# Schedule of the embedding-row gathers on the GpSimd queue across the chunks of a batch tile

A Trainium2 kernel in raw Bass, reviewed for correctness before it was run.

## The reference

~~~python
import numpy as np
import jax
import jax.numpy as jnp
def _softmax(x, axis=-1):
    return jax.nn.softmax(x, axis=axis)
def _gelu(x):
    return jax.nn.gelu(x, approximate=True)
def _silu(x):
    return jax.nn.silu(x)
def _sigmoid(x):
    return jax.nn.sigmoid(x)
def _layernorm(x, axis=-1, eps=1e-05):
    m = jnp.mean(x, axis=axis, keepdims=True)
    v = jnp.var(x, axis=axis, keepdims=True)
    return (x - m) / jnp.sqrt(v + eps)
def _scatter_add(tgt, idx, src, axis=0):
    return tgt.at[idx].add(src)
def _segment_sum(src, seg, n):
    return jax.ops.segment_sum(src, seg, n)
kernel_name = 'mk_dlrm_tower_d1_rec_r8_3f83d3'
def setup_inputs(seed: int=0):
    np.random.seed(seed)
    _w = jnp.asarray
    def _rec_inputs():
        import jax
        import jax.numpy as jnp
        _tk = jax.random.key(seed)
        dense_ctx = jax.random.normal(jax.random.fold_in(_tk, 190), (1024, 16), jnp.float32)
        ids = jnp.stack([jax.random.randint(jax.random.fold_in(_tk, 200 + f), (1024,), 0, v, jnp.int32) for f, v in enumerate([12500, 125000, 125000, 1250, 1250, 125000, 1000, 1250, 12500, 12500, 12500, 1000, 1250, 1250, 1250, 12500, 1000, 1000, 1250, 1000, 1000, 1000, 1000, 1250, 12500, 1250, 1250, 12500, 1250, 1250, 1000, 1000])], axis=1)
        tbl_0 = 0.05 * jax.random.normal(jax.random.fold_in(_tk, 500 + 0), (12500, 64), jnp.float32)
        tbl_1 = 0.05 * jax.random.normal(jax.random.fold_in(_tk, 500 + 1), (125000, 64), jnp.float32)
        tbl_2 = 0.05 * jax.random.normal(jax.random.fold_in(_tk, 500 + 2), (125000, 64), jnp.float32)
        tbl_3 = 0.05 * jax.random.normal(jax.random.fold_in(_tk, 500 + 3), (1250, 64), jnp.float32)
        tbl_4 = 0.05 * jax.random.normal(jax.random.fold_in(_tk, 500 + 4), (1250, 64), jnp.float32)
        tbl_5 = 0.05 * jax.random.normal(jax.random.fold_in(_tk, 500 + 5), (125000, 64), jnp.float32)
        tbl_6 = 0.05 * jax.random.normal(jax.random.fold_in(_tk, 500 + 6), (1000, 64), jnp.float32)
        tbl_7 = 0.05 * jax.random.normal(jax.random.fold_in(_tk, 500 + 7), (1250, 64), jnp.float32)
        tbl_8 = 0.05 * jax.random.normal(jax.random.fold_in(_tk, 500 + 8), (12500, 64), jnp.float32)
        tbl_9 = 0.05 * jax.random.normal(jax.random.fold_in(_tk, 500 + 9), (12500, 64), jnp.float32)
        tbl_10 = 0.05 * jax.random.normal(jax.random.fold_in(_tk, 500 + 10), (12500, 64), jnp.float32)
        tbl_11 = 0.05 * jax.random.normal(jax.random.fold_in(_tk, 500 + 11), (1000, 64), jnp.float32)
        tbl_12 = 0.05 * jax.random.normal(jax.random.fold_in(_tk, 500 + 12), (1250, 64), jnp.float32)
        tbl_13 = 0.05 * jax.random.normal(jax.random.fold_in(_tk, 500 + 13), (1250, 64), jnp.float32)
        tbl_14 = 0.05 * jax.random.normal(jax.random.fold_in(_tk, 500 + 14), (1250, 64), jnp.float32)
        tbl_15 = 0.05 * jax.random.normal(jax.random.fold_in(_tk, 500 + 15), (12500, 64), jnp.float32)
        tbl_16 = 0.05 * jax.random.normal(jax.random.fold_in(_tk, 500 + 16), (1000, 64), jnp.float32)
        tbl_17 = 0.05 * jax.random.normal(jax.random.fold_in(_tk, 500 + 17), (1000, 64), jnp.float32)
        tbl_18 = 0.05 * jax.random.normal(jax.random.fold_in(_tk, 500 + 18), (1250, 64), jnp.float32)
        tbl_19 = 0.05 * jax.random.normal(jax.random.fold_in(_tk, 500 + 19), (1000, 64), jnp.float32)
        tbl_20 = 0.05 * jax.random.normal(jax.random.fold_in(_tk, 500 + 20), (1000, 64), jnp.float32)
        tbl_21 = 0.05 * jax.random.normal(jax.random.fold_in(_tk, 500 + 21), (1000, 64), jnp.float32)
        tbl_22 = 0.05 * jax.random.normal(jax.random.fold_in(_tk, 500 + 22), (1000, 64), jnp.float32)
        tbl_23 = 0.05 * jax.random.normal(jax.random.fold_in(_tk, 500 + 23), (1250, 64), jnp.float32)
        tbl_24 = 0.05 * jax.random.normal(jax.random.fold_in(_tk, 500 + 24), (12500, 64), jnp.float32)
        tbl_25 = 0.05 * jax.random.normal(jax.random.fold_in(_tk, 500 + 25), (1250, 64), jnp.float32)
        tbl_26 = 0.05 * jax.random.normal(jax.random.fold_in(_tk, 500 + 26), (1250, 64), jnp.float32)
        tbl_27 = 0.05 * jax.random.normal(jax.random.fold_in(_tk, 500 + 27), (12500, 64), jnp.float32)
        tbl_28 = 0.05 * jax.random.normal(jax.random.fold_in(_tk, 500 + 28), (1250, 64), jnp.float32)
        tbl_29 = 0.05 * jax.random.normal(jax.random.fold_in(_tk, 500 + 29), (1250, 64), jnp.float32)
        tbl_30 = 0.05 * jax.random.normal(jax.random.fold_in(_tk, 500 + 30), (1000, 64), jnp.float32)
        tbl_31 = 0.05 * jax.random.normal(jax.random.fold_in(_tk, 500 + 31), (1000, 64), jnp.float32)
        _rk = jax.random.fold_in(_tk, 7)
        W_top1 = 0.0693375 * jax.random.normal(jax.random.fold_in(_tk, 801), (208, 512), jnp.float32)
        W_top2 = 0.0441942 * jax.random.normal(jax.random.fold_in(_tk, 802), (512, 256), jnp.float32)
        W_top3 = 0.0625 * jax.random.normal(jax.random.fold_in(_tk, 803), (256, 1), jnp.float32)
        b_top1 = jnp.zeros((512,), jnp.float32)
        b_top2 = jnp.zeros((256,), jnp.float32)
        return (dense_ctx, ids, tbl_0, tbl_1, tbl_2, tbl_3, tbl_4, tbl_5, tbl_6, tbl_7, tbl_8, tbl_9, tbl_10, tbl_11, tbl_12, tbl_13, tbl_14, tbl_15, tbl_16, tbl_17, tbl_18, tbl_19, tbl_20, tbl_21, tbl_22, tbl_23, tbl_24, tbl_25, tbl_26, tbl_27, tbl_28, tbl_29, tbl_30, tbl_31, W_top1, b_top1, W_top2, b_top2, W_top3)
    dense_ctx, ids, tbl_0, tbl_1, tbl_2, tbl_3, tbl_4, tbl_5, tbl_6, tbl_7, tbl_8, tbl_9, tbl_10, tbl_11, tbl_12, tbl_13, tbl_14, tbl_15, tbl_16, tbl_17, tbl_18, tbl_19, tbl_20, tbl_21, tbl_22, tbl_23, tbl_24, tbl_25, tbl_26, tbl_27, tbl_28, tbl_29, tbl_30, tbl_31, W_top1, b_top1, W_top2, b_top2, W_top3 = _rec_inputs()
    def _L0_rec_setup():
        import jax, jax.numpy as jnp
        import numpy as np
        F0 = 32
        D = 64
        B = 256
        def _cin_layer(h, h0, W, b):
            Hn = h.shape[1]
            Mn = h0.shape[1]
            Wr = W.reshape(W.shape[0], Hn, Mn)
            x = jnp.einsum('bhd,bmd,ohm->bod', h, h0, Wr) + b[None, :, None]
            return jax.nn.relu(x)
        key = jax.random.key(seed)
        k1, k2, k3 = jax.random.split(key, 3)
        inputs = jax.random.normal(k1, (B, F0, D), dtype=jnp.float32)
        W1 = jax.random.normal(k2, (128, F0 * F0), dtype=jnp.float32) * (1.0 / np.sqrt(F0 * F0))
        b1 = jnp.zeros((128,), dtype=jnp.float32)
        W2 = jax.random.normal(k3, (128, 64 * F0), dtype=jnp.float32) * (1.0 / np.sqrt(64 * F0))
        b2 = jnp.zeros((128,), dtype=jnp.float32)
        return {'inputs': inputs, 'W1': W1, 'b1': b1, 'W2': W2, 'b2': b2}
    _L0_rec_all = _L0_rec_setup()
    _L0_rec_in = {k: v for k, v in _L0_rec_all.items() if k in ('W1', 'b1', 'W2', 'b2')}
    del _L0_rec_all
    return {'dense_ctx': dense_ctx, 'ids': ids, 'tbl_0': tbl_0, 'tbl_1': tbl_1, 'tbl_2': tbl_2, 'tbl_3': tbl_3, 'tbl_4': tbl_4, 'tbl_5': tbl_5, 'tbl_6': tbl_6, 'tbl_7': tbl_7, 'tbl_8': tbl_8, 'tbl_9': tbl_9, 'tbl_10': tbl_10, 'tbl_11': tbl_11, 'tbl_12': tbl_12, 'tbl_13': tbl_13, 'tbl_14': tbl_14, 'tbl_15': tbl_15, 'tbl_16': tbl_16, 'tbl_17': tbl_17, 'tbl_18': tbl_18, 'tbl_19': tbl_19, 'tbl_20': tbl_20, 'tbl_21': tbl_21, 'tbl_22': tbl_22, 'tbl_23': tbl_23, 'tbl_24': tbl_24, 'tbl_25': tbl_25, 'tbl_26': tbl_26, 'tbl_27': tbl_27, 'tbl_28': tbl_28, 'tbl_29': tbl_29, 'tbl_30': tbl_30, 'tbl_31': tbl_31, 'W_top1': W_top1, 'b_top1': b_top1, 'W_top2': W_top2, 'b_top2': b_top2, 'W_top3': W_top3, 'L0_rec_W1': _L0_rec_in['W1'], 'L0_rec_b1': _L0_rec_in['b1'], 'L0_rec_W2': _L0_rec_in['W2'], 'L0_rec_b2': _L0_rec_in['b2']}
def reference(dense_ctx, ids, tbl_0, tbl_1, tbl_2, tbl_3, tbl_4, tbl_5, tbl_6, tbl_7, tbl_8, tbl_9, tbl_10, tbl_11, tbl_12, tbl_13, tbl_14, tbl_15, tbl_16, tbl_17, tbl_18, tbl_19, tbl_20, tbl_21, tbl_22, tbl_23, tbl_24, tbl_25, tbl_26, tbl_27, tbl_28, tbl_29, tbl_30, tbl_31, W_top1, b_top1, W_top2, b_top2, W_top3, L0_rec_W1, L0_rec_b1, L0_rec_W2, L0_rec_b2):
    import jax
    import jax.numpy as jnp
    def _L0_rec_ref(inputs, W1, b1, W2, b2):
        import jax, jax.numpy as jnp
        import numpy as np
        F0 = 32
        D = 64
        B = 256
        def _cin_layer(h, h0, W, b):
            Hn = h.shape[1]
            Mn = h0.shape[1]
            Wr = W.reshape(W.shape[0], Hn, Mn)
            x = jnp.einsum('bhd,bmd,ohm->bod', h, h0, Wr) + b[None, :, None]
            return jax.nn.relu(x)
        h0 = inputs
        x1 = _cin_layer(h0, h0, W1, b1)
        next_hidden = x1[:, :64]
        direct1 = x1[:, 64:]
        direct2 = _cin_layer(next_hidden, h0, W2, b2)
        result = jnp.concatenate([direct1, direct2], axis=1)
        return jnp.sum(result, axis=-1)
    e = jnp.stack([tbl_0[ids[:, 0]], tbl_1[ids[:, 1]], tbl_2[ids[:, 2]], tbl_3[ids[:, 3]], tbl_4[ids[:, 4]], tbl_5[ids[:, 5]], tbl_6[ids[:, 6]], tbl_7[ids[:, 7]], tbl_8[ids[:, 8]], tbl_9[ids[:, 9]], tbl_10[ids[:, 10]], tbl_11[ids[:, 11]], tbl_12[ids[:, 12]], tbl_13[ids[:, 13]], tbl_14[ids[:, 14]], tbl_15[ids[:, 15]], tbl_16[ids[:, 16]], tbl_17[ids[:, 17]], tbl_18[ids[:, 18]], tbl_19[ids[:, 19]], tbl_20[ids[:, 20]], tbl_21[ids[:, 21]], tbl_22[ids[:, 22]], tbl_23[ids[:, 23]], tbl_24[ids[:, 24]], tbl_25[ids[:, 25]], tbl_26[ids[:, 26]], tbl_27[ids[:, 27]], tbl_28[ids[:, 28]], tbl_29[ids[:, 29]], tbl_30[ids[:, 30]], tbl_31[ids[:, 31]]], axis=1)
    z = _L0_rec_ref(e, L0_rec_W1, L0_rec_b1, L0_rec_W2, L0_rec_b2)
    z = z.reshape(z.shape[0], -1)
    h = jnp.concatenate([z, dense_ctx], axis=1)
    h = jnp.maximum(h @ W_top1 + b_top1, 0.0)
    h = jnp.maximum(h @ W_top2 + b_top2, 0.0)
    y = h @ W_top3
    return y
_drawn_inputs = setup_inputs
def setup_inputs(seed=0):
    import zlib
    import numpy as np
    out = dict(_drawn_inputs(seed))
    spreads = {'b_top1': (0.0, 2.0),
     'b_top2': (0.0, 2.0),
     'L0_rec_b1': (0.0, 0.318),
     'L0_rec_b2': (0.0, 0.714)}
    factors = {'tbl_0': 8.0,
     'tbl_1': 8.0,
     'tbl_2': 8.0,
     'tbl_3': 8.0,
     'tbl_4': 8.0,
     'tbl_5': 8.0,
     'tbl_6': 8.0,
     'tbl_7': 8.0,
     'tbl_8': 8.0,
     'tbl_9': 8.0,
     'tbl_10': 8.0,
     'tbl_11': 8.0,
     'tbl_12': 8.0,
     'tbl_13': 8.0,
     'tbl_14': 8.0,
     'tbl_15': 8.0,
     'tbl_16': 8.0,
     'tbl_17': 8.0,
     'tbl_18': 8.0,
     'tbl_19': 8.0,
     'tbl_20': 8.0,
     'tbl_21': 8.0,
     'tbl_22': 8.0,
     'tbl_23': 8.0,
     'tbl_24': 8.0,
     'tbl_25': 8.0,
     'tbl_26': 8.0,
     'tbl_27': 8.0,
     'tbl_28': 8.0,
     'tbl_29': 8.0,
     'tbl_30': 8.0,
     'tbl_31': 8.0,
     'L0_rec_W1': 8.0,
     'L0_rec_W2': 8.0,
     'dense_ctx': 8.0}
    for name, (base, spread) in spreads.items():
        noise = np.random.default_rng([zlib.crc32(name.encode()), seed]).standard_normal(out[name].shape)
        drawn = base * np.exp(spread * noise) if base else spread * noise
        out[name] = jnp.asarray(drawn.astype(out[name].dtype))
    for name, factor in factors.items():
        out[name] = (out[name] * factor).astype(out[name].dtype)
    return out
~~~

## The kernel before

This version deadlocked:

~~~text
DeadlockException: Deadlock detected!
simulate(): machine quiescent with 11 timeline(s) still parked — deadlock:
  core 0 I-2534: parked on DeviceAcquire { device: Engine { engine: PE, component: WAIT_STAGE }, role: OTHER, parts: DeviceParts { mask: 65535, mode: 0 } }
  core 0 I-2534: parked on SemWait { wait: SyncWait { sync_type: semaphore, id: 123, ant_name: Some("s_high"), wait_mode: sem_ge_reg, wait_value: None, wait_reg: Some("PE_tmp_2531") }, receive_overhead_ns: 29 }
  core 0 I-2535: parked on DeviceAcquire { device: Engine { engine: PE, component: WAIT_STAGE }, role: OTHER, parts: DeviceParts { mask: 65535, mode: 0 } }
  core 0 I-2537: parked on DeviceAcquire { device: Engine { engine: PE, component: WAIT_STAGE }, role: OTHER, parts: DeviceParts { mask: 65535, mode: 0 } }
  core 0 I-2539: parked on DeviceAcquire { device: Engine { engine: PE, component: WAIT_STAGE }, role: OTHER, parts: DeviceParts { mask: 65535, mode: 0 } }
  core 0 I-3152: parked on SemWait { wait: SyncWait { sync_type: semaphore, id: 105, ant_name: Some("s_rows"), wait_mode: sem_ge_reg, wait_value: None, wait_reg: Some("Activation_tmp_3149") }, receive_overhead_ns: 4 }
  core 0 I-4090: parked on SemWait { wait: SyncWait { sync_type: semaphore, id: 111, ant_name: Some("s_hi"), wait_mode: sem_ge_reg, wait_value: None, wait_reg: Some("DVE_tmp_3651") }, receive_overhead_ns: 11 }
[cut]
~~~

~~~python
from contextlib import ExitStack
import concourse.bass as bass
from concourse import mybir
F32 = mybir.dt.float32
F32R = mybir.dt.float32r
BF16 = mybir.dt.bfloat16
I32 = mybir.dt.int32
U32 = mybir.dt.uint32
ALU = mybir.AluOpType
ACT = mybir.ActivationFunctionType
AX_X = mybir.AxisListType.X
P = 128
FIELDS = 32
D = 64
NB = 1024
TILES = NB // P
DD = 4
N = DD * P
PER_TILE = D // DD
CHUNKS = TILES * PER_TILE
HID = 64
CIN = 128
DENSE = 16
TOP1, TOP2 = 512, 256
PARTS = 3
YS, XS = 4, 4
BETA = (31, 30, 16, 13)
B16 = 2
SPLIT = XS - 1
WHOLE_RING = 8
RAW_RING = 6
PART_RING = 6
WHOLE = (YS - 1) + YS + 1
L1_AT, E_AT = YS - 1, 2 * YS - 1
PAIRS = YS * SPLIT
EMB_TILES = 2
MT1, MT2 = TOP1 // P, TOP2 // P
HALF = 512
def whole_before(c):
    return c * WHOLE + YS
def dlrm_tower(nc, dense, ids, tables, W_top1, b_top1, W_top2, b_top2, W_top3,
               W1a, W1b, b1, W2, b2, identity, select, out):
    with ExitStack() as ctx:
        def sb(name, shape, dt=F32):
            return ctx.enter_context(nc.sbuf_tensor(name, shape, dt))
        def sem(name):
            return ctx.enter_context(nc.semaphore(name))
        idx = sb("idx", [P, TILES, FIELDS], I32)
        idxs = sb("idxs", [P, FIELDS], I32)
        land = sb("land", [P, FIELDS, D])
        emb = sb("emb", [P, FIELDS, EMB_TILES * D])
        ident = sb("ident", [P, P])
        sel32 = sb("sel32", [PARTS * FIELDS, YS + 1, P])
        sel = sb("sel", [PARTS * FIELDS, YS + 1, P], BF16)
        identb = sb("identb", [P, P], BF16)
        w1t = sb("w1t", [P, YS + 1, CIN])
        w2t = sb("w2t", [P, YS * XS, CIN])
        w1s = sb("w1s", [P, YS, CIN])
        bias1 = sb("bias1", [P, 1])
        bias2 = sb("bias2", [P, 1])
        parts = sb("parts", [P, DD, PARTS, FIELDS], BF16)
        rest = sb("rest", [P, DD, FIELDS])
        stack = sb("stack", [PARTS * FIELDS, 2, N], BF16)
        bsb = sb("bsb", [P, 2, N])
        w2h = sb("w2h", [P, PAIRS, CIN], F32R)
        w2l = sb("w2l", [P, PAIRS, CIN], F32R)
        whole = sb("whole", [P, WHOLE_RING, N])
        raw = sb("raw", [P, RAW_RING, N])
        high = sb("high", [P, PART_RING, N], F32R)
        low = sb("low", [P, PART_RING, N], F32R)
        xr = sb("xr", [P, 2, XS, N])
        p16 = sb("p16", [P, N])
        d1 = sb("d1", [P, N])
        d2 = sb("d2", [P, N])
        z1 = sb("z1", [P, TILES * N])
        z2 = sb("z2", [P, TILES * N])
        za = sb("za", [P, NB])
        zb = sb("zb", [P, NB])
        wt1 = sb("wt1", [P, 2, TOP1])
        wt2 = sb("wt2", [P, MT1, TOP2])
        wt3 = sb("wt3", [P, MT2])
        bt1 = sb("bt1", [P, MT1])
        bt2 = sb("bt2", [P, MT2])
        ysb = sb("ysb", [1, NB])
        h1 = sb("h1", [P, MT1, HALF])
        h2 = sb("h2", [P, MT2, HALF])
        ybank = ctx.enter_context(nc.psum_tensor("ybank", [P, YS + 1, N], F32))
        misc = ctx.enter_context(nc.psum_tensor("misc", [P, N], F32))
        acc2 = ctx.enter_context(nc.psum_tensor("acc2", [P, 2, N], F32))
        misc_b = misc[:, :].bitcast(BF16)
        def ytile(j, parity):
            return ybank[:, YS if j == 0 and parity else j, :]
        s_idx = sem("s_idx")
        s_const = sem("s_const")
        s_w = sem("s_w")
        s_top = sem("s_top")
        s_gath = sem("s_gath")
        s_rows = sem("s_rows")
        s_idxs = sem("s_idxs")
        s_zero = sem("s_zero")
        s_cast = sem("s_cast")
        s_w1 = sem("s_w1")
        s_w2 = sem("s_w2")
        s_hi = sem("s_hi")
        s_rest = sem("s_rest")
        s_mid = sem("s_mid")
        s_parts = sem("s_parts")
        s_tp = sem("s_tp")
        s_stack = sem("s_stack")
        s_bgen = sem("s_bgen")
        s_b = sem("s_b")
        s_y = sem("s_y")
        s_whole = sem("s_whole")
        s_p16 = sem("s_p16")
        s_raw = sem("s_raw")
        s_high = sem("s_high")
        s_low = sem("s_low")
        s_wused = sem("s_wused")
        s_sum1 = sem("s_sum1")
        s_pused = sem("s_pused")
        s_x = sem("s_x")
        s_shuf = sem("s_shuf")
        s_d1 = sem("s_d1")
        s_d2 = sem("s_d2")
        s_z1 = sem("s_z1")
        s_z2 = sem("s_z2")
        s_zf = sem("s_zf")
        s_mm = sem("s_mm")
        s_act = sem("s_act")
        s_out = sem("s_out")
        block = ctx.enter_context(nc.Block())
        @block.sync
        def _(sp):
            sp.dma_start(idx[:, :, :], ids.rearrange("(t p) f -> p t f", p=P)).then_inc(s_idx, 16)
            sp.dma_start(ident[:, :], identity).then_inc(s_const, 16)
            sp.dma_start(sel32[:, :, :], select.rearrange("p (j n) -> p j n", n=P)).then_inc(s_const, 16)
            sp.dma_start(w1t[:, :, :], W1a.rearrange("p (t o) -> p t o", o=CIN)).then_inc(s_w, 16)
            sp.dma_start(w1s[:, :, :], W1b.rearrange("p (t o) -> p t o", o=CIN)).then_inc(s_w, 16)
            sp.dma_start(w2t[:, :, :], W2.rearrange("p (t o) -> p t o", o=CIN)).then_inc(s_w, 16)
            sp.dma_start(bias1[:, :], b1).then_inc(s_w, 16)
            sp.dma_start(bias2[:, :], b2).then_inc(s_w, 16)
            sp.wait_ge(s_zero, 3)
            z_rows = HID + CIN
            sp.dma_start(wt1[HID:P, 0, :], W_top1[0:HID, :]).then_inc(s_top, 16)
            sp.dma_start(wt1[:, 1, :], W_top1[HID:z_rows, :]).then_inc(s_top, 16)
            sp.dma_start(wt1[0:DENSE, 0, :], W_top1[z_rows:z_rows + DENSE, :]).then_inc(s_top, 16)
            sp.dma_start(wt2[:, :, :], W_top2.rearrange("(k p) n -> p k n", p=P)).then_inc(s_top, 16)
            sp.dma_start(wt3[:, :], W_top3).then_inc(s_top, 16)
            sp.dma_start(bt1[:, :], b_top1).then_inc(s_top, 16)
            sp.dma_start(bt2[:, :], b_top2).then_inc(s_top, 16)
            sp.dma_start(za[0:DENSE, :], dense).then_inc(s_top, 16)
            for t in range(EMB_TILES):
                sp.wait_ge(s_gath, 16 * FIELDS * (t + 1))
                sp.dma_start(emb[:, :, t * D:(t + 1) * D], land[:, :, :]).then_inc(s_rows, 16)
            with sp.Fori(EMB_TILES, TILES) as t:
                sp.wait_ge(s_gath, t * (16 * FIELDS) + 16 * FIELDS)
                sp.wait_ge(s_parts, t * PER_TILE - PER_TILE)
                sp.dma_start(emb[:, :, bass.ds(t % EMB_TILES * D, D)], land[:, :, :]).then_inc(s_rows, 16)
            sp.wait_ge(s_act, 2 * (MT1 + MT2 + 1))
            sp.dma_start(out.rearrange("b o -> o b"), ysb[0:1, :]).then_inc(s_out, 16)
            sp.wait_ge(s_out, 16)
        @block.gpsimd
        def _(pool):
            def gather(f):
                nc.gpsimd.indirect_dma_start(
                    land[:, f, :], None, tables[f],
                    bass.IndirectOffsetOnAxis(idxs[:, f:f + 1].bitcast(U32), 0)).then_inc(s_gath, 16)
            def next_rows(t):
                nc.gpsimd.tensor_copy(idxs[:, :], idx[:, t, :] if isinstance(t, int) else
                                      idx[:, bass.ds(t, 1), :].rearrange("p t f -> p (t f)")).then_inc(s_idxs, 1)
            def low_parts(c, k):
                for i in range(k, k + SPLIT):
                    pool.wait_ge(s_high, c * PAIRS + i + 1)
                    if not (isinstance(c, int) and c == 0 and i < PART_RING):
                        pool.wait_ge(s_pused, c * PAIRS + (i + 1 - PART_RING))
                    nc.gpsimd.tensor_tensor(low[:, i % PART_RING, :], raw[:, i % RAW_RING, :],
                                            high[:, i % PART_RING, :].bitcast(F32), ALU.subtract)\
                      .then_inc(s_low, 1)
            def iteration(c, fields):
                for g in range(YS):
                    if g == YS - 1:
                        for f in fields:
                            gather(f)
                    low_parts(c, g * SPLIT)
            pool.wait_ge(s_idx, 16)
            next_rows(0)
            pool.wait_ge(s_idxs, 1)
            for f in range(FIELDS):
                gather(f)
            each = FIELDS // PER_TILE
            pool.wait_ge(s_rows, 16)
            next_rows(1)
            pool.wait_ge(s_idxs, 2)
            for g in range(PER_TILE):
                iteration(g, range(g * each, (g + 1) * each))
            with pool.Fori(1, TILES - 1) as t:
                pool.wait_ge(s_rows, t * 16 + 16)
                next_rows(t + 1)
                pool.wait_ge(s_idxs, t + 2)
                for g in range(PER_TILE):
                    iteration(t * PER_TILE + g, range(g * each, (g + 1) * each))
            with pool.Fori(CHUNKS - PER_TILE, CHUNKS) as c:
                iteration(c, ())
        def transpose_parts(pe, c):
            pe.wait_ge(s_parts, c + 1)
            for dd in range(DD):
                last = nc.tensor.transpose(misc_b[0:PARTS * FIELDS, dd * P:(dd + 1) * P],
                                           parts[:, dd, :, :].rearrange("p k f -> p (k f)"), identb[:, :])
            last.then_inc(s_tp, 1)
        def make_y(j, parity):
            nc.tensor.matmul(ytile(j, parity), sel[:, j, :], stack[:, parity, :],
                             start=True, stop=True).then_inc(s_y, 1)
        def make_b(pe, c, parity):
            pe.wait_ge(s_stack, c + 1)
            nc.tensor.matmul(misc[:, :], sel[:, YS, :], stack[:, parity, :],
                             start=True, stop=True).then_inc(s_bgen, 1)
        def use_whole(pe, before, k, psum, weights, start, stop=False):
            pe.wait_ge(s_whole, before + k + 1)
            nc.tensor.matmul(psum, weights, whole[:, (k - L1_AT) % WHOLE_RING, :], start=start, stop=stop)\
              .then_inc(s_wused, 1)
        def layer1(pe, c, before, k):
            pe.wait_ge(s_b, c + 1)
            for j in range(YS):
                use_whole(pe, before, k + j, misc[:, :], w1t[:, j, :], start=(j == 0))
            pe.wait_ge(s_p16, c + 1)
            nc.tensor.matmul(misc[:, :], w1t[:, YS, :], p16[:, :], start=False, stop=True).then_inc(s_sum1, 1)
        def use_split(pe, c, k, j, a, psum, last=False):
            slot, tile = k % PART_RING, j * SPLIT + a - 1
            pe.wait_ge(s_high, c * PAIRS + k + 1)
            nc.tensor.matmul(psum, w2h[:, tile, :], high[:, slot, :], start=False, stop=False)
            nc.tensor.matmul(psum, w2l[:, tile, :], high[:, slot, :], start=False, stop=False)
            pe.wait_ge(s_low, c * PAIRS + k + 1)
            nc.tensor.matmul(psum, w2h[:, tile, :], low[:, slot, :], start=False, stop=last)\
              .then_inc(s_pused, 1)
        @block.tensor
        def _(pe):
            pe.wait_ge(s_const, 32)
            pe.wait_ge(s_w, 16 * 5)
            pe.wait_ge(s_w1, 2)
            pe.wait_ge(s_w2, 2)
            pe.wait_ge(s_cast, 2)
            transpose_parts(pe, 0)
            make_b(pe, 0, 0)
            for j in range(YS):
                make_y(j, 0)
            layer1(pe, 0, -L1_AT, L1_AT)
            pe.wait_ge(s_x, 2)
            pe.wait_ge(s_d1, 1)
            transpose_parts(pe, 1)
            def iteration(c, parity, last1=False, last2=False, start2=True):
                at = whole_before(c)
                sum2 = acc2[:, parity, :]
                if start2:
                    pe.wait_ge(s_d2, c - 1)
                for j in range(1, YS):
                    use_whole(pe, at, j - 1, sum2, w2t[:, j * XS, :], start=(j == 1))
                if not last1:
                    make_b(pe, c + 1, 1 - parity)
                    make_y(0, 1 - parity)
                for j in range(1, YS):
                    for a in range(1, XS):
                        if not last1 and a == XS - 1:
                            pe.wait_ge(s_raw, c * PAIRS + j * SPLIT)
                            make_y(j, 1 - parity)
                        use_split(pe, c, (j - 1) * SPLIT + a - 1, j, a, sum2)
                skip = 0 if last1 else YS
                if not last1:
                    layer1(pe, c + 1, at, L1_AT)
                use_whole(pe, at, L1_AT + skip, sum2, w2t[:, 0, :], start=False)
                for a in range(1, XS):
                    use_split(pe, c, (YS - 1) * SPLIT + a - 1, 0, a, sum2, last=(a == XS - 1))
                if not last2:
                    pe.wait_ge(s_x, 2 * c + 4)
                    pe.wait_ge(s_d1, c + 2)
                    transpose_parts(pe, c + 2)
            iteration(0, 0, start2=False)
            iteration(1, 1, start2=False)
            with pe.Fori(2, CHUNKS - 3, 2) as c:
                iteration(c, 0)
                iteration(c + 1, 1)
            iteration(CHUNKS - 2, 0, last2=True)
            iteration(CHUNKS - 1, 1, last1=True, last2=True)
            pe.wait_ge(s_top, 16 * 8)
            n = 0
            for half in range(NB // HALF):
                cols = slice(half * HALF, (half + 1) * HALF)
                pe.wait_ge(s_zf, 2 * (half + 1))
                for m in range(MT1):
                    if n >= YS:
                        pe.wait_ge(s_act, n - YS + 1)
                    for k, z in enumerate((za, zb)):
                        last = nc.tensor.matmul(ybank[:, n % YS, :], wt1[:, k, m * P:(m + 1) * P], z[:, cols],
                                                start=(k == 0), stop=(k == 1))
                    last.then_inc(s_mm, 1)
                    n += 1
                for m in range(MT2):
                    pe.wait_ge(s_act, n)
                    for k in range(MT1):
                        last = nc.tensor.matmul(ybank[:, n % YS, :], wt2[:, k, m * P:(m + 1) * P],
                                                h1[:, k, :], start=(k == 0), stop=(k == MT1 - 1))
                    last.then_inc(s_mm, 1)
                    n += 1
                pe.wait_ge(s_act, n)
                for k in range(MT2):
                    last = nc.tensor.matmul(ybank[0:1, n % YS, :], wt3[:, k:k + 1], h2[:, k, :],
                                            start=(k == 0), stop=(k == MT2 - 1))
                last.then_inc(s_mm, 1)
                n += 1
        def chunk_rows(c):
            return emb[:, :, bass.ds(c % (EMB_TILES * PER_TILE) * DD, DD)].rearrange("p f d -> p d f")
        def split_high(act, c):
            act.wait_ge(s_rows, c // PER_TILE * 16 + 16)
            act.wait_ge(s_tp, c)
            nc.scalar.copy(parts[:, :, 0, :], chunk_rows(c)).then_inc(s_hi, 1)
        def split_middle(act, c):
            act.wait_ge(s_rest, c + 1)
            nc.scalar.copy(parts[:, :, 1, :], rest[:, :, :]).then_inc(s_mid, 1)
        def copy_stack(act, c, parity):
            act.wait_ge(s_tp, c + 1)
            nc.scalar.copy(stack[:, parity, :], misc_b[0:PARTS * FIELDS, 0:N]).then_inc(s_stack, 1)
        def copy_b(act, c, parity):
            act.wait_ge(s_bgen, c + 1)
            nc.scalar.copy(bsb[:, parity, :], misc[:, :]).then_inc(s_b, 1)
        def high_parts(act, c, k):
            for i in range(k, k + SPLIT):
                act.wait_ge(s_raw, c * PAIRS + i + 1)
                if not (isinstance(c, int) and c == 0 and i < PART_RING):
                    act.wait_ge(s_pused, c * PAIRS + (i + 1 - PART_RING))
                nc.scalar.copy(high[:, i % PART_RING, :], raw[:, i % RAW_RING, :]).then_inc(s_high, 1)
        def relu1(act, c, parity, first=False):
            act.wait_ge(s_sum1, c + 1)
            for half in range(2):
                nc.scalar.activation(xr[half * HID:(half + 1) * HID, parity, 0, :], misc[0:HID, :], ACT.Relu,
                                     bias=bias1[0:HID, :]).then_inc(s_x, 1)
            if not first:
                act.wait_ge(s_z1, c)
            nc.scalar.activation(d1[HID:P, :], misc[HID:P, :], ACT.Relu, bias=bias1[HID:P, :]).then_inc(s_d1, 1)
        @block.scalar
        def _(act):
            act.wait_ge(s_const, 32)
            nc.scalar.copy(identb[:, :], ident[:, :]).then_inc(s_cast, 1)
            nc.scalar.copy(sel[:, :, :], sel32[:, :, :]).then_inc(s_cast, 1)
            act.wait_ge(s_w, 16 * 5)
            act.wait_ge(s_rows, 16)
            nc.scalar.copy(parts[:, :, 0, :], emb[:, :, 0:DD].rearrange("p f d -> p d f")).then_inc(s_hi, 1)
            split_middle(act, 0)
            copy_stack(act, 0, 0)
            copy_b(act, 0, 0)
            split_high(act, 1)
            split_middle(act, 1)
            relu1(act, 0, 0, first=True)
            def iteration(c, parity, last1=False, last2=False, first=False):
                if not last1:
                    copy_stack(act, c + 1, 1 - parity)
                high_parts(act, c, 0)
                if not last2:
                    split_high(act, c + 2)
                if not last1:
                    copy_b(act, c + 1, 1 - parity)
                high_parts(act, c, SPLIT)
                if not last2:
                    split_middle(act, c + 2)
                high_parts(act, c, 2 * SPLIT)
                high_parts(act, c, 3 * SPLIT)
                if not last1:
                    relu1(act, c + 1, 1 - parity)
                act.wait_ge(s_pused, c * PAIRS + PAIRS)
                if not first:
                    act.wait_ge(s_z2, c)
                nc.scalar.activation(d2[:, :], acc2[:, parity, :], ACT.Relu, bias=bias2[:, :]).then_inc(s_d2, 1)
            iteration(0, 0, first=True)
            iteration(1, 1)
            with act.Fori(2, CHUNKS - 3, 2) as c:
                iteration(c, 0)
                iteration(c + 1, 1)
            iteration(CHUNKS - 2, 0, last2=True)
            iteration(CHUNKS - 1, 1, last1=True, last2=True)
            act.wait_ge(s_top, 16 * 8)
            n = 0
            for half in range(NB // HALF):
                cols = slice(half * HALF, (half + 1) * HALF)
                for m in range(MT1):
                    act.wait_ge(s_mm, n + 1)
                    nc.scalar.activation(h1[:, m, :], ybank[:, n % YS, :], ACT.Relu,
                                         bias=bt1[:, m:m + 1]).then_inc(s_act, 1)
                    n += 1
                for m in range(MT2):
                    act.wait_ge(s_mm, n + 1)
                    nc.scalar.activation(h2[:, m, :], ybank[:, n % YS, :], ACT.Relu,
                                         bias=bt2[:, m:m + 1]).then_inc(s_act, 1)
                    n += 1
                act.wait_ge(s_mm, n + 1)
                nc.scalar.copy(ysb[0:1, cols], ybank[0:1, n % YS, :]).then_inc(s_act, 1)
                n += 1
        def split_rest(dve, c):
            dve.wait_ge(s_hi, c + 1)
            nc.vector.tensor_tensor(rest[:, :, :], chunk_rows(c), parts[:, :, 0, :], ALU.subtract)\
              .then_inc(s_rest, 1)
        def split_low(dve, c):
            dve.wait_ge(s_mid, c + 1)
            nc.vector.tensor_tensor(parts[:, :, 2, :], rest[:, :, :], parts[:, :, 1, :], ALU.subtract)\
              .then_inc(s_parts, 1)
        def make_whole(dve, before, k, y, x, wait=True):
            if wait:
                dve.wait_ge(s_wused, before + k + 1 - WHOLE_RING)
            nc.vector.tensor_tensor(whole[:, (k - L1_AT) % WHOLE_RING, :], y, x, ALU.mult).then_inc(s_whole, 1)
        def products1(dve, c, parity, before, k, first=False):
            dve.wait_ge(s_b, c + 1)
            for j in range(YS):
                dve.wait_ge(s_y, YS * c + j + 1)
                make_whole(dve, before, k + j, ytile(j, parity), bsb[:, parity, :],
                           wait=not isinstance(c, int) or c > 1)
            rows = slice(B16 * FIELDS, (B16 + 1) * FIELDS)
            if not first:
                dve.wait_ge(s_sum1, c)
            nc.vector.tensor_tensor(p16[0:FIELDS, :], ytile(0, parity)[0:FIELDS, :], bsb[rows, parity, :],
                                    ALU.mult).then_inc(s_p16, 1)
        def make_split(dve, c, k, y, x):
            if not (isinstance(c, int) and c == 0 and k < RAW_RING):
                dve.wait_ge(s_low, c * PAIRS + (k + 1 - RAW_RING))
            nc.vector.tensor_tensor(raw[:, k % RAW_RING, :], y, x, ALU.mult).then_inc(s_raw, 1)
        def add_z(dve, c, z, d, lo, ready, done):
            dve.wait_ge(ready, c + 1)
            if not isinstance(c, int) or c > 0:
                dve.wait_ge(done, c)
            here = z[lo:P, bass.ds(c // PER_TILE * N, N)]
            nc.vector.tensor_tensor(here, here, d[lo:P, :], ALU.add).then_inc(done, 1)
        @block.vector
        def _(dve):
            nc.vector.memset(p16[:, :], 0.0).then_inc(s_zero, 1)
            nc.vector.memset(za[:, :], 0.0).then_inc(s_zero, 1)
            nc.vector.memset(wt1[:, 0, :], 0.0).then_inc(s_zero, 1)
            nc.vector.memset(z1[:, :], 0.0).then_inc(s_zero, 1)
            nc.vector.memset(z2[:, :], 0.0).then_inc(s_zero, 1)
            dve.wait_ge(s_w, 16 * 5)
            nc.vector.tensor_tensor(w1t[:, 1:YS, :], w1t[:, 1:YS, :], w1s[:, 1:YS, :], ALU.add).then_inc(s_w1, 1)
            nc.vector.tensor_tensor(w1t[:, 0, :], w1t[:, 0, :], w1s[:, 0, :], ALU.add).then_inc(s_w1, 1)
            def tiles(w, a0):
                return w[:, :, :].rearrange("p (j a) o -> p j (a o)", j=YS)[:, :, a0 * CIN:]
            nc.vector.tensor_copy(tiles(w2h, 0), tiles(w2t, 1)).then_inc(s_w2, 1)
            dve.wait_ge(s_w2, 1)
            nc.vector.tensor_tensor(tiles(w2l, 0), tiles(w2t, 1), tiles(w2h, 0).bitcast(F32), ALU.subtract)\
              .then_inc(s_w2, 1)
            split_rest(dve, 0)
            split_low(dve, 0)
            dve.wait_ge(s_zero, 5)
            products1(dve, 0, 0, -L1_AT, L1_AT, first=True)
            split_rest(dve, 1)
            split_low(dve, 1)
            def iteration(c, parity, last1=False, last2=False, first=False):
                at = whole_before(c)
                dve.wait_ge(s_x, 2 * c + 2)
                dve.wait_ge(s_y, YS * c + YS)
                for j in range(1, YS):
                    make_whole(dve, at, j - 1, ytile(j, parity), xr[:, parity, 0, :], wait=not first)
                for j in range(1, YS):
                    for a in range(1, XS):
                        if j == 1:
                            nc.vector.stream_shuffle(xr[:, parity, a, :], xr[:, parity, 0, :],
                                                     [(i + a) % FIELDS for i in range(FIELDS)]).then_inc(s_shuf, 1)
                            dve.wait_ge(s_shuf, c * SPLIT + a)
                        make_split(dve, c, (j - 1) * SPLIT + a - 1, ytile(j, parity), xr[:, parity, a, :])
                    if j == 1 and not last2:
                        split_rest(dve, c + 2)
                    if j == 2 and not last2:
                        split_low(dve, c + 2)
                add_z(dve, c, z1, d1, HID, s_d1, s_z1)
                if not first:
                    add_z(dve, c - 1, z2, d2, 0, s_d2, s_z2)
                if not last1:
                    products1(dve, c + 1, 1 - parity, at, L1_AT)
                skip = 0 if last1 else YS
                make_whole(dve, at, L1_AT + skip, ytile(0, parity), xr[:, parity, 0, :])
                for a in range(1, XS):
                    make_split(dve, c, (YS - 1) * SPLIT + a - 1, ytile(0, parity), xr[:, parity, a, :])
            iteration(0, 0, first=True)
            iteration(1, 1)
            with dve.Fori(2, CHUNKS - 3, 2) as c:
                iteration(c, 0)
                iteration(c + 1, 1)
            iteration(CHUNKS - 2, 0, last2=True)
            iteration(CHUNKS - 1, 1, last1=True, last2=True)
            add_z(dve, CHUNKS - 1, z2, d2, 0, s_d2, s_z2)
            dve.wait_ge(s_z1, CHUNKS)
            dve.wait_ge(s_z2, CHUNKS)
            for half in range(NB // HALF):
                cols = slice(half * HALF, (half + 1) * HALF)
                wide = slice(half * HALF * DD, (half + 1) * HALF * DD)
                for z, zs, lo in ((z1, za, HID), (z2, zb, 0)):
                    nc.vector.tensor_reduce(zs[lo:P, cols].rearrange("p (t b) -> p t b", b=P),
                                            z[lo:P, wide].rearrange("p (t d b) -> p t b d", d=DD, b=P),
                                            AX_X, ALU.add).then_inc(s_zf, 1)
def kernel(**inputs):
    import numpy as np
    import concourse.bacc as bacc
    from concourse.bass_utils import run_bass_kernel_spmd
    select = np.zeros((PARTS * FIELDS, YS + 1, 4, FIELDS), np.float32)
    for j in range(YS + 1):
        for q in range(4):
            turn = BETA[q] if j == YS else 4 * j + 16 * (q // 2)
            for i in range(FIELDS):
                select[(i + turn) % FIELDS::FIELDS, j, q, i] = 1.0
    def pair_rows(q, i, j, a):
        y = (i + 4 * j + 16 * (q // 2)) % FIELDS
        return (32 * (q % 2) + (i + a) % FIELDS, y)
    q, i = (v.reshape(-1) for v in np.meshgrid(np.arange(4), np.arange(FIELDS), indexing="ij"))
    w1 = np.asarray(inputs["L0_rec_W1"]).reshape(CIN, FIELDS, FIELDS)
    w2 = np.asarray(inputs["L0_rec_W2"]).reshape(CIN, HID, FIELDS)
    w1a = np.zeros((P, YS + 1, CIN), w1.dtype)
    w1b = np.zeros((P, YS, CIN), w1.dtype)
    for j in range(YS):
        y, b = (i + 4 * j + 16 * (q // 2)) % FIELDS, (i + np.array(BETA)[q]) % FIELDS
        w1a[:, j], w1b[:, j] = w1[:, y, b].T, w1[:, b, y].T
    w1b[B16 * FIELDS:(B16 + 1) * FIELDS, 0] = 0
    first = np.arange(FIELDS)
    w1a[0:FIELDS, YS] = w1[:, first, (first + 16) % FIELDS].T
    w2p = np.stack([w2[(slice(None), *pair_rows(q, i, j, a))].T for j in range(YS) for a in range(XS)], axis=1)
    arrays = {f"tbl_{f}": np.ascontiguousarray(inputs[f"tbl_{f}"]) for f in range(FIELDS)}
    for name in ("ids", "W_top1", "W_top2"):
        arrays[name] = np.ascontiguousarray(inputs[name])
    arrays["dense"] = np.ascontiguousarray(np.asarray(inputs["dense_ctx"]).T)
    for name, parts in (("b_top1", MT1), ("b_top2", MT2), ("W_top3", MT2), ("L0_rec_b1", 1), ("L0_rec_b2", 1)):
        arrays[name] = np.ascontiguousarray(np.asarray(inputs[name]).reshape(parts, P).T)
    arrays["W1a"], arrays["W1b"], arrays["W2"] = w1a.reshape(P, -1), w1b.reshape(P, -1), w2p.reshape(P, -1)
    arrays["identity"] = np.eye(P, dtype=np.float32)
    arrays["select"] = select.reshape(PARTS * FIELDS, (YS + 1) * P)
    nc = bacc.Bacc("TRN2", target_bir_lowering=False, num_devices=1)
    aps = {name: nc.dram_tensor(f"in_{name}", a.shape, mybir.dt.from_np(a.dtype), kind="ExternalInput").ap()
           for name, a in arrays.items()}
    out = nc.dram_tensor("out", (NB, 1), F32, kind="ExternalOutput").ap()
    dlrm_tower(nc, aps["dense"], aps["ids"], [aps[f"tbl_{f}"] for f in range(FIELDS)],
               aps["W_top1"], aps["b_top1"], aps["W_top2"], aps["b_top2"], aps["W_top3"],
               aps["W1a"], aps["W1b"], aps["L0_rec_b1"], aps["W2"], aps["L0_rec_b2"],
               aps["identity"], aps["select"], out)
    r = run_bass_kernel_spmd(nc, [{f"in_{name}": a for name, a in arrays.items()}], core_ids=[0])
    return r.results[0]["out"]
~~~

## The change

The kernel prefetches the next 128-row tile's embedding rows while the current tile's 16 chunks are computed. Previously the 32 field gathers were spread two per chunk over all 16 chunks, although the scalar engine starts splitting a chunk two iterations ahead. The change packs the gathers into the first `GATHER_IN = PER_TILE - 3` chunks, two or three at a time. The rows can then land and be copied into `emb` before the look-ahead asks for them.

~~~diff
--- before.py
+++ after.py
@@ -32,8 +32,9 @@
 PART_RING = 6
 WHOLE = (YS - 1) + YS + 1
 L1_AT, E_AT = YS - 1, 2 * YS - 1
 PAIRS = YS * SPLIT
+GATHER_IN = PER_TILE - 3
 EMB_TILES = 2
 MT1, MT2 = TOP1 // P, TOP2 // P
 HALF = 512
 def whole_before(c):
@@ -186,20 +187,21 @@
             next_rows(0)
             pool.wait_ge(s_idxs, 1)
             for f in range(FIELDS):
                 gather(f)
-            each = FIELDS // PER_TILE
+            def share(g):
+                return range(min(g, GATHER_IN) * FIELDS // GATHER_IN, min(g + 1, GATHER_IN) * FIELDS // GATHER_IN)
             pool.wait_ge(s_rows, 16)
             next_rows(1)
             pool.wait_ge(s_idxs, 2)
             for g in range(PER_TILE):
-                iteration(g, range(g * each, (g + 1) * each))
+                iteration(g, share(g))
             with pool.Fori(1, TILES - 1) as t:
                 pool.wait_ge(s_rows, t * 16 + 16)
                 next_rows(t + 1)
                 pool.wait_ge(s_idxs, t + 2)
                 for g in range(PER_TILE):
-                    iteration(t * PER_TILE + g, range(g * each, (g + 1) * each))
+                    iteration(t * PER_TILE + g, share(g))
             with pool.Fori(CHUNKS - PER_TILE, CHUNKS) as c:
                 iteration(c, ())
         def transpose_parts(pe, c):
             pe.wait_ge(s_parts, c + 1)
~~~

## The check

The check is the build for the chip, then a run in the instruction-level simulator with its race detector on. The run must end, and the outputs must be finite and agree with the reference within bounds. The ways it can end:

A. it passes
B. a data race: two accesses to the same memory (SBUF, PSUM or DRAM) that nothing orders, a PSUM bank conflict among them
C. a semaphore race: a wait that different increments can meet, or an increment or clear that is not ordered with a wait and can change what the wait sees
D. deadlock or hang: instructions wait on each other for ever, whether the build finds the cycle, the simulator stops, or the run times out
E. NaN or inf turns up in an output or on the way
F. wrong values: finite, but they differ from the reference by more than the check allows
G. a read of memory that was never written or still holds another tile's data, or an access out of bounds
H. the build refuses the kernel: no space, an operand or instruction that the hardware rules do not allow, or a check of the builder such as low-precision accumulation
I. the chip stops the program with an error

## The review, before the run

**Old cycle.** In iteration c = 16t+14, ScalarE runs `high_parts(act, c, 0)` and then `split_high(act, c + 2)`. That call needs `s_rows >= (t+1)*16 + 16`, so all of tile t+1 must be in `emb`. The old last gathers sat in chunk 16t+15, behind low parts that need ScalarE's highs of 16t+14 and 16t+15. This matches the parked waits on `s_rows`, `s_high` and `s_hi`.

**Does the new place break it?** The last fields go out at g = 12, before `low_parts(c, 9)` of chunk 16t+12. ScalarE ends iteration 16t+13 with `act.wait_ge(s_pused, c * PAIRS + PAIRS)`. PE's third split matmul waits on `s_low`, so GpSimd has finished chunk 16t+13 by then. All gathers are therefore issued before ScalarE can block at 16t+14. The copy on the sync queue also needs `s_parts >= 16t` for tile t+1; DVE gives that in iteration 16t-3. No cycle remains.

**Share arithmetic.** `share(g)` gives 0–2, 2–4, 4–7, … 29–32, then empty for g = 13..15. Every field appears exactly once, 32 per tile, so `s_gath` still reaches 512(t+1). Tile 0 and `Fori(1, TILES - 1)` gather tiles 1 to 7; the last loop gathers none.

**`land` and `idxs`.** GpSimd waits `s_rows >= t*16 + 16` before `next_rows(t + 1)`. The copy of tile t out of `land` has then landed, and it waited for every gather reading `idxs`. Gathers start only after the `s_idxs` wait. Only one tile's increments are ever pending on `s_gath`, and one copy's on `s_rows`, so neither wait is ambiguous.

**`emb`.** The slot for tile t held tile t-2. `s_parts >= 16(t-1)` covers the last ScalarE and DVE reads of it, through `s_hi`, `s_rest` and `s_mid`. Copies of one tile run beside reads of the other, in interleaved columns that share no byte. The old run never got that far, so this overlap is new.

**Rings.**
- `raw`, `high`, `low`: six slots, 12 per chunk, each reuse waits for index minus six (`s_low`, `s_pused`). Safe.
- `whole`: eight per chunk with a reuse wait of n-7. Chunk 0's first four entries are reused at distance seven without a wait, but DVE has passed `s_x >= 2`, so layer 1 of chunk 0 is finished. Safe.
- `stack`, `bsb`, `xr` by parity: overwritten only after PE or DVE has left chunk c-1. Safe.

**PSUM.** Five y banks, one `misc`, two `acc2` make eight.
- `make_y(j)` waits `s_raw >= c*12 + 3j`, past DVE's last read of bank j.
- Tile 0 alternates banks 0 and 4.
- `misc` goes transpose, `s_stack`, B, `s_b`, layer 1, then `s_x` and `s_d1`.
- `acc2` waits `s_d2 >= c - 1`.
- The two open accumulation groups lie in different banks, as the Trainium skill's PSUM page requires here, where both use `start=True` on all 128 partitions.

**Never executed before.** Loops end at 125 on PE, ScalarE and DVE; 126 and 127 are static. In chunk 127 `skip = 0` gives slot 0 on both producer and consumer, and the DVE wait is `s_wused >= 1016`, with 1020 reached after chunk 126. Final counts agree: `s_pused` 1536, `s_z2` 128, `s_rows` 128, `s_act` 14. The tail waits for `s_zf`, so reusing `ybank` is safe.

**Layout and numerics.** Layer-1 differences cover 0 and 17..31, plus 16 through `p16`; `w1b` is zeroed for difference 0. Layer-2 offsets 4j + 16(q//2) - a cover all 32 residues. Three bf16 parts carry the rows, and the fp32r split keeps three of four products. Unused rows of `p16`, `za` and `wt1` are cleared first.

**Least trust.** The dynamic copy `emb[:, :, bass.ds(t % EMB_TILES * D, D)]` with its tile-boundary waits, because no earlier run reached it. Its offsets alternate 0 and 64, matching `chunk_rows`. The accuracy of the fp32r split is the next doubt.

A 83%, B 4%, C 2%, D 4%, E 1%, F 4%, G 1%, H 0.5%, I 0.5%

Forecast: A.

## The result

The version passed the check.

## Why

The two runs differ only in where the GpSimd queue issues the gathers. The earlier one stopped with ScalarE parked on `s_rows`, PE on `s_high` and DVE on `s_hi`; this one ends with right values. So gather placement decided the outcome.

**The old cycle, first tile boundary.** ScalarE's iteration 14 runs, in code order, `high_parts(act, c, 0)`, then `split_high(act, c + 2)`, then `high_parts(act, c, SPLIT)`. For chunk 16, `act.wait_ge(s_rows, c // PER_TILE * 16 + 16)` asks for 32; for chunks up to 15 it asked for 16. ScalarE therefore stops there with `s_high` at 14*12+3 = 171.

GpSimd, in chunk 14, runs `low_parts` for g = 0, then g = 1, and only at g = 3 issues gathers. At g = 1 it waits for `s_high` 172. With two fields per chunk it had issued 28 of tile 1's 32. The sync queue waits for 1024 on `s_gath`, of which 960 can come, so `s_rows` stays at 16. ScalarE needs the rows, the rows need GpSimd, and GpSimd needs ScalarE. By the same count PE waits for 172 and DVE for `s_hi` 17, which fits the report. The report is cut, and GpSimd's own wait is not in the printed part.

**Why the new place holds.** The last fields now go out in chunk 16t+12, before its `low_parts` at g = 3. ScalarE cannot leave iteration 16t+13 until `act.wait_ge(s_pused, c * PAIRS + PAIRS)` passes. Each `s_pused` follows PE's wait on `s_low`, so GpSimd has by then finished chunk 16t+13. Every gather is issued before ScalarE can block.

The other condition on the copy, `sp.wait_ge(s_parts, t * PER_TILE - PER_TILE)`, is met long before: for tile t+1 it asks 16t, reached in DVE's iteration 16t-3.

**How near the edge is.** By the same trace, `PER_TILE - 2` would also be free of the cycle. `PER_TILE - 1` would put the last fields in chunk 16t+14 behind `low_parts` at g = 1 and 2, and the cycle would return. Neither was run.

**The share.** 32 fields do not divide by 13. `share` takes differences of `g * FIELDS // GATHER_IN`, so the ranges join without gaps, and the `min` empties them for g = 13 to 15. Two fields per chunk over 13 chunks would issue only 26, and `s_gath` would fall short. Without the `min`, g = 13 would ask for `tables[32]`. Neither was run.

**Buffers reused from tile to tile.**
- `land` and `idxs`: `pool.wait_ge(s_rows, t * 16 + 16)` follows the copy out of `land`, which followed every gather that read `idxs`.
- `emb`: the `s_parts` wait covers ScalarE's and DVE's last reads of the half, through `s_mid`, `s_rest` and `s_hi`. The copy of tile t also waits for that tile's last gathers, which GpSimd issues after highs of chunk 16(t-1)+12, long past those reads, so by the trace the `s_parts` wait is a second guard.

The pass does not show how much time the spare chunk buys, or whether any engine stalls at a tile boundary.

## On a chip

Nothing shown was run on a chip. By the code the hand-overs of the gathered rows are counted waits, so slower gathers should cost time and not correctness; GpSimd's descriptor writing can be held up by a DVE instruction in a 2-port perf mode, which `tensor_tensor` does not have (the Trainium skill, "SBUF — State Buffer"). Whether the chip rounds the `F32R` splits as the simulator does is settled by nothing shown.

## The review in hindsight

The forecast was right. The deciding step placed the last gathers in chunk 16t+12 and then used ScalarE's closing `s_pused` wait in iteration 16t+13, with PE's wait on `s_low`, to show that GpSimd is past them before `split_high` can block. It also checked the second condition on the copy, `s_parts`, and the uneven `share`, which are two places where a change of this kind could still hang.

Its account of the old cycle names only the gathers of chunk 16t+15. Those of 16t+14 were stuck as well, since GpSimd stops at g = 1 of that chunk. This does not alter the conclusion, but it is what shows that moving the last gathers one chunk earlier would not have been enough.

The place it trusted least, the dynamic copy into `emb`, held, as its own reasoning on `s_parts` had said.

## What to carry to other kernels

When one in-order queue does both prefetch and compute, find the earliest wait on another engine that needs the whole prefetch, and check that the last prefetch instruction stands before any work that depends on what follows that wait. Look-ahead moves that deadline forward: a consumer reading two chunks ahead blocks two chunks before the boundary. When a fixed number of transfers is spread over a new number of steps, add up the shares, because a wait on the full count hangs if one is dropped.
